# A change to a kernel

A Trainium2 kernel in raw Bass. Each change is traced through the code before it is run; then its result is given, and at the end why.

## The inputs

From the reference program:

~~~python
kernel_name = 'mk_adj_resnorm_d2_adj_r2_3a7ebd'
_drawn_inputs = setup_inputs
def setup_inputs(seed: int=0):
    np.random.seed(seed)
    _w = jnp.asarray
    def _rec_inputs():
        import jax
        import jax.numpy as jnp
        _gk = jax.random.key(seed)
        x = 7.22e-05 + 1 * jax.random.normal(jax.random.fold_in(_gk, 1), (16, 512, 128), jnp.float32)
        _a = jax.random.bernoulli(jax.random.fold_in(_gk, 2), 0.03125, (512, 512))
        _a = jnp.logical_or(_a, jnp.swapaxes(_a, -1, -2))
        _a = jnp.logical_or(_a, jnp.eye(512, dtype=bool))
        _af = _a.astype(jnp.float32)
        _af = _af * jax.random.uniform(jax.random.fold_in(_gk, 3), (512, 512), jnp.float32, 0.05, 0.000976562)
        adj = _af
        return (x, adj)
    x, adj = _rec_inputs()
    def _L0_gnn_setup():
        import jax, jax.numpy as jnp
        import numpy as np
        N_STEPS = 8
        SPATIAL_SCALE = 1.0
        key = jax.random.key(seed)
        ks = jax.random.split(key, 6)
        B, N, D = (32, 512, 128)
        x = jax.random.normal(ks[0], (B, N, D), dtype=jnp.float32)
        adj_mx = jax.random.uniform(ks[1], (N, N), dtype=jnp.float32) / N
        alpha_train = jnp.ones((N,), dtype=jnp.float32)
        w = jnp.eye(D, dtype=jnp.float32) + 0.01 * jax.random.normal(ks[2], (D, D), dtype=jnp.float32)
        d = jax.random.uniform(ks[3], (D,), dtype=jnp.float32)
        fc_in_w = jax.random.normal(ks[4], (D, D), dtype=jnp.float32) * (1.0 / np.sqrt(D))
        fc_in_b = jnp.zeros((D,), dtype=jnp.float32)
        return {'x': x, 'adj_mx': adj_mx, 'alpha_train': alpha_train, 'w': w, 'd': d, 'fc_in_w': fc_in_w, 'fc_in_b': fc_in_b, 'vt': 0}
    _L0_gnn_all = _L0_gnn_setup()
    _L0_gnn_in = {k: v for k, v in _L0_gnn_all.items() if k in ('alpha_train', 'w', 'd', 'fc_in_w', 'fc_in_b')}
    del _L0_gnn_all
    def _L1_gnn_setup():
        import jax, jax.numpy as jnp
        import numpy as np
        B, N, IN_DIM, OUT_DIM, H = (2, 2048, 128, 128, 4)
        HEAD_DIM = OUT_DIM // H
        EDGE_P = 0.01
        key = jax.random.key(seed)
        k1, k2, k3 = jax.random.split(key, 3)
        h = jax.random.normal(k1, (B, N, IN_DIM), dtype=jnp.float32)
        W = jax.random.normal(k2, (IN_DIM, 3 * OUT_DIM), dtype=jnp.float32) / np.sqrt(IN_DIM)
        adj = (jax.random.uniform(k3, (N, N)) < EDGE_P).astype(jnp.float32)
        adj = jnp.maximum(adj, jnp.eye(N, dtype=jnp.float32))
        return {'h': h, 'W': W, 'adj': adj}
    _L1_gnn_all = _L1_gnn_setup()
    _L1_gnn_in = {k: v for k, v in _L1_gnn_all.items() if k in ('W',)}
    del _L1_gnn_all
    return {'x': x, 'adj': adj, 'L0_gnn_alpha_train': _L0_gnn_in['alpha_train'], 'L0_gnn_w': _L0_gnn_in['w'], 'L0_gnn_d': _L0_gnn_in['d'], 'L0_gnn_fc_in_w': _L0_gnn_in['fc_in_w'], 'L0_gnn_fc_in_b': _L0_gnn_in['fc_in_b'], 'L1_gnn_W': _L1_gnn_in['W']}
def setup_inputs(seed=0):
    import zlib
    import numpy as np
    out = dict(_drawn_inputs(seed))
    spreads = {'L0_gnn_alpha_train': (1.0, 0.2), 'L0_gnn_fc_in_b': (0.0, 0.1)}
    factors = {}
    for name, (base, spread) in spreads.items():
        noise = np.random.default_rng([zlib.crc32(name.encode()), seed]).standard_normal(out[name].shape)
        drawn = base * np.exp(spread * noise) if base else spread * noise
        out[name] = jnp.asarray(drawn.astype(out[name].dtype))
    for name, factor in factors.items():
        out[name] = (out[name] * factor).astype(out[name].dtype)
    return out
~~~

## The kernel

This version passes the check below. Parts that the changes do not touch are left out, as marked.

~~~python
from contextlib import ExitStack
import concourse.bass as bass
from concourse import mybir
F32 = mybir.dt.float32
F32R = mybir.dt.float32r
ALU = mybir.AluOpType
ACT = mybir.ActivationFunctionType
B, N, D = 16, 512, 128
P = 128
NT = N // P
GB = 2
GD = GB * D
TU = N // GD
UPS = NT // TU
NG = B // GB
STEPS = 8
DT = 1.0 / STEPS
H = 4
HD = D // H
SCALE = HD ** -0.5
EPS = 1e-5
NEG = -1e30
SLOT = D + 2
RS = STEPS + 1
PW = 3
BLK = RS // PW
QUAD = 32
KS = 3 * HD
IPG = GB
PREP = IPG
ATT = IPG + 1
END = IPG + 2
U_X, U_Z, U_C = 0, GB, PW * GB
U_B = U_C + UPS
UPG = U_B + (BLK - 1) * UPS
EPB = UPG // 2
EVENTS = [
    ("HORNER", 0, 0), ("PV", 0, 0), ("PV", 1, 0),
    ("TR", 0, 0), ("TR", 0, 1), ("S", 1, 0), ("S", 1, 1), ("LN1A", 0, 0),
    ("HORNER", 1, 0), ("PV", 2, 0), ("PV", 3, 0),
    ("TR", 0, 2), ("TR", 0, 3), ("S", 1, 2), ("S", 1, 3), ("OT", 0, 0), ("LN1B", 0, 0),
    ("HORNER", 2, 0),
    ("TR", 1, 0), ("TR", 1, 1), ("S", 2, 0), ("S", 2, 1), ("CB", 0, 0),
    ("HORNER", 3, 0), ("X1T", 0, 0),
    ("TR", 1, 2), ("TR", 1, 3), ("S", 2, 2), ("S", 2, 3), ("LN2A", 0, 0),
    ("HORNER", 4, 0), ("Q", 1, 0), ("QL", 1, 0),
    ("TR", 2, 0), ("TR", 2, 1), ("S", 3, 0), ("S", 3, 1), ("LN2B", 0, 0),
    ("HORNER", 5, 0), ("K", 2, 0), ("KL", 2, 0),
    ("TR", 2, 2), ("TR", 2, 3), ("S", 3, 2), ("S", 3, 3),
    ("HORNER", 6, 0),
    ("TR", 3, 0), ("TR", 3, 1), ("S0", 0, 0), ("S0", 0, 1),
    ("HORNER", 7, 0), ("V", 3, 0),
    ("TR", 3, 2), ("TR", 3, 3), ("S0", 0, 2), ("S0", 0, 3),
    ("HORNER", 8, 0),
]
LATE_EVENTS = [
    ("S", 1, 0), ("S", 1, 1), ("LN1A", 0, 0), ("S", 1, 2), ("S", 1, 3),
    ("PV", 0, 0), ("PV", 1, 0), ("PV", 2, 0), ("PV", 3, 0), ("OT", 0, 0),
    ("TR", 0, 0), ("TR", 0, 1), ("TR", 0, 2), ("TR", 0, 3),
    ("S", 2, 0), ("S", 2, 1), ("LN1B", 0, 0), ("S", 2, 2), ("S", 2, 3), ("CB", 0, 0),
    ("X1T", 0, 0),
    ("TR", 1, 0), ("TR", 1, 1), ("TR", 1, 2), ("TR", 1, 3),
    ("Q", 1, 0), ("S", 3, 0), ("S", 3, 1), ("S", 3, 2), ("QL", 1, 0), ("S", 3, 3), ("K", 2, 0),
    ("LN2A", 0, 0), ("KL", 2, 0),
    ("TR", 2, 0), ("TR", 2, 1), ("TR", 2, 2), ("TR", 2, 3), ("LN2B", 0, 0),
    ("TR", 3, 0), ("TR", 3, 1), ("TR", 3, 2), ("TR", 3, 3), ("V", 3, 0),
    ("S0", 0, 0), ("S0", 0, 1), ("S0", 0, 2), ("S0", 0, 3),
    ("S0", 1, 0), ("S0", 1, 1), ("S0", 1, 2), ("S0", 1, 3),
]
HORNER = [
    [[("XT", 0)], [("XT", 1), ("Z", 0)], [("Z", 1)], [("Z", 2)], [("Z", 3)],
     [("C", 0)], [("C", 1)], [], [("BC", 0)]],
    [[], [("BM", 0)], [("BC", 1)], [("BM", 1)], [("BC", 2), ("XS", 0), ("XS", 1)], [("BM", 2)],
     [("BC", 3)], [], [("BM", 3)]],
]
PREP_KINDS = ("LN1A", "LN1B", "X1T", "Q", "QL", "K", "KL", "V", "S0")
ATT_KINDS = ("TR", "S")
END_KINDS = ("PV", "OT", "CB", "LN2A", "LN2B")
MPB = 4
def events(j, horner, prep, att, end):
    late = att and not horner
    for kind, n, i in LATE_EVENTS if late else EVENTS:
        if late and kind == "S" and n == 1 and not (prep and j == 0):
            continue
        if kind == "HORNER":
            for piece, m in HORNER[j][n] if horner else ():
                yield piece, m, 0
        elif prep and kind in PREP_KINDS or att and kind in ATT_KINDS or end and kind in END_KINDS:
            yield kind, n, i
def run_iterations(eng, iteration):
    for j in range(IPG):
        iteration(0, j, True, False, False, False)
    for j in range(IPG):
        iteration(1, j, True, True, j > 0, False)
    with eng.Fori(2, NG - 1) as g:
        for j in range(IPG):
            iteration(g, j, True, True, True, True)
    for j in range(IPG):
        iteration(NG - 1, j, True, True, True, True)
    for j in range(IPG):
        iteration(NG, j, False, True, True, True)
    iteration(NG + 1, 0, False, False, True, True)
    iteration(NG + 1, 1, False, False, False, True)
def carry_waits(eng, passed):
    eng.sem_inc(passed, 1)
def gnn_kernel(nc, x, adj, alpha, w, d, fc_w, fc_b, w_qkv, out):
    with ExitStack() as ctx:
        def sb(name, shape, dt=F32):
            return ctx.enter_context(nc.sbuf_tensor(name, shape, dt))
        def sem(name):
            return ctx.enter_context(nc.semaphore(name))
        ident = sb("ident", [P, P])
        mask = sb("mask", [P, NT, N])
        PTh = sb("PTh", [P, PW, NT, N], F32R)
        PTl = sb("PTl", [P, PW, NT, N], F32R)
        R = sb("R", [P, RS, D])
        rb = sb("rb", [P, BLK, D], F32R)
# ... lines 118 to 124 left out
        xin = sb("xin", [P, GB, NT, D])
# ... lines 126 to 133 left out
        qh = sb("qh", [P, N], F32R)
        ql = sb("ql", [P, N], F32R)
        kh = sb("kh", [P, N], F32R)
        kl = sb("kl", [P, N], F32R)
        Qs = sb("Qs", [P, H, N], F32R)
        Ks = sb("Ks", [P, H, N], F32R)
        sel = Ks[:, 0:PW, 0:P]
        spread = Ks[:, PW, 0:D]
        V = sb("V", [P, 2, NT, D])
        w_sb, wT, wdT, Qm = (x1res[:, 0, t, :] for t in range(4))
        decay_ident = x1res[:, 1, 3, :]
        bcols = bass.AP(x1res, NT * D, [list(x1res[:, 0, 0, :].ap[0]), [3 * QUAD, BLK], [1, 3 * QUAD]])
        Sm = sb("Sm", [P, 2, N])
        negmax = sb("negmax", [P, H * NT])
        E = sb("E", [P, 2, NT, N])
        ET = sb("ET", [P, H, NT, N])
        oT = sb("oT", [P, N])
        sums = sb("sums", [P, 2, H * NT])
# ... lines 152 to 157 left out
        rstd = sb("rstd", [P, 2, NT])
        minus_half = sb("minus_half", [P, NT])
        Rst = bass.AP(zT, 0, [list(zT[:, 0, 0, :].ap[0]), [(RS + 1) * SLOT, 2], [SLOT, RS + 1], [1, SLOT]])
        P_sb = E[:, 0, :, :]
        adj_sb = E[:, 1, :, :]
        Ph, Pl = (bass.AP(part, 0, [[2 * NT * GD, P], [N, NT], [1, N]]) for part in (Yh, Yl))
        def bank(name):
            return ctx.enter_context(nc.psum_tensor(name, [P, N], F32))
        psL = [bank("psL0"), bank("psL1")]
        psS = [bank("psS0"), bank("psS1")]
        psE = [bank("psE0"), bank("psE1")]
        psO = bank("psO")
        psM = bank("psM")
        R_BANKS = [psL[0], psL[1], psO]
        P_BANKS = psS + psE
        in_w = sem("in_w")
        in_adj = [sem(f"in_adj{t}") for t in range(NT)]
        in_fc = sem("in_fc")
# ... lines 176 to 182 left out
        c_vec = sem("c_vec")
# ... lines 184 to 192 left out
        pt_lo = sem("pt_lo")
# ... lines 194 to 196 left out
        bias_mm = sem("bias_mm")
        bias_hi = sem("bias_hi")
        bias_lo = sem("bias_lo")
        xin_in = sem("xin_in")
        l0_mm = sem("l0_mm")
        l0_hi = sem("l0_hi")
        l0_ev = [sem("l0_ev0"), sem("l0_ev1")]
        x_high = sem("x_high")
        x_split = sem("x_split")
# ... lines 206 to 209 left out
        m_ev = sem("m_ev")
        stacked = [sem(f"stacked{h}") for h in range(H)]
        s_mm = sem("s_mm")
        s_max = sem("s_max")
        s_exp = sem("s_exp")
        t_mm = sem("t_mm")
        t_ev = [sem("t_ev0"), sem("t_ev1")]
        o_mm = sem("o_mm")
        o_ev = sem("o_ev")
        c_mm = sem("c_mm")
# ... lines 220 to 226 left out
        C_FREE = 1
        Y_FREE = 16
        def f(ap):
            return ap.bitcast(F32)
        def e_bank(horner, i):
            return psE[i % 2] if horner else (psE + psL)[i]
        def is_last(g):
            return isinstance(g, int) and g == NG - 1
        def units(n):
            return slice(n * TU, (n + 1) * TU)
        def s_unit(a, h, i):
            return (a * H + h) * NT + i
        x_v = x.rearrange("b (t p) d -> p b t d", p=P)
# ... lines 240 to 242 left out
        def _(sp):
# ... lines 244 to 249 left out
            sp.dma_start(Rst[:, 0, 1, 0:D], fc_w).then_inc(in_fc, 16)
            sp.dma_start(Rst[:, 0, 1, D:D + 1], fc_b.rearrange("(p a) -> p a", a=1)).then_inc(in_fc, 16)
            sp.dma_start(W_sb[:, :], w_qkv).then_inc(in_qkv, 16)
            sp.dma_start(xin[:, :, :, :], x_v[:, 0:GB]).then_inc(xin_in, 16)
            def iteration(g, j, horner, prep, attend, end):
                it = g * IPG + j
                if horner and j == 0 and not is_last(g):
                    sp.wait_ge(l0_mm, UPG * g + GB)
                    sp.wait_ge(x_split, (g + 1) * GB)
                    sp.dma_start(xin[:, :, :, :], x_v[:, bass.ds((g + 1) * GB, GB)]).then_inc(xin_in, 16)
                def store():
                    sp.wait_ge(y_done, it - END + 1)
                    sp.dma_start(out_v[:, bass.ds(it - END, 1)],
                                 y[:, :, :].rearrange("p (o t) d -> p o t d", o=1)).then_inc(y_out, 16)
                def stack(dst, parts, h):
                    rows = slice(h * HD, (h + 1) * HD)
                    for r, part in enumerate(parts):
                        sp.dma_start(f(dst[r * HD:(r + 1) * HD, h, :]),
                                     f(part[rows, :])).then_inc(stacked[h], 16)
                if end and (horner or not prep):
                    store()
                if prep:
                    for h in range(H):
                        if attend:
                            sp.wait_ge(s_mm, s_unit(it - ATT, h, NT))
                        if h == 0:
                            sp.wait_ge(m_ev, MPB * (it - PREP) + 2)
                        stack(Qs, (qh, ql, qh), h)
                        if h == 0:
                            sp.wait_ge(m_ev, MPB * (it - PREP) + 3)
                        stack(Ks, (kh, kh, kl), h)
                        if not horner and h == 1:
                            store()
            run_iterations(sp, iteration)
            sp.wait_ge(y_out, 16 * B + Y_FREE)
        @block.gpsimd
        def _(pool):
            nc.gpsimd.memset(ident[:, :], 0.0).then_inc(c_ident, 1)
            pool.wait_ge(c_ident, 1)
            nc.gpsimd.affine_select(out=ident[:, :], in_=ident[:, :], compare_op=ALU.not_equal, fill=1.0,
# ... lines 290 to 303 left out
            for t in range(NT):
                pool.wait_ge(p_hi, t + 1)
                nc.gpsimd.tensor_tensor(Pl[:, t, :], P_sb[:, t, :], f(Ph[:, t, :]),
                                        ALU.subtract).then_inc(p_lo, 1)
            def low_x(g, b):
                pool.wait_ge(x_high, g * GB + b + 1)
                nc.gpsimd.tensor_tensor(Xl[:, b], xin[:, b], f(Xh[:, b]), ALU.subtract).then_inc(x_split, 1)
            for b in range(GB):
                low_x(0, b)
            def inverse_root(which, count):
                pool.wait_ge(ln[which], 3 * count + 3)
                nc.gpsimd.tensor_tensor(rstd[:, which, :], var[:, which, :], minus_half[:, :],
                                        ALU.pow).then_inc(root[which], 1)
            def iteration(g, j, horner, prep, attend, end):
                it = g * IPG + j
                if prep:
                    inverse_root(0, it - PREP)
                if end:
                    inverse_root(1, it - END)
                if prep:
                    pool.wait_ge(x1_done, it - PREP + 1)
                    if end:
                        pool.wait_ge(z_done, it - END + 1)
                    carry_waits(pool, pool_passed)
                    nc.gpsimd.tensor_copy(x1res[:, j, :, :], x1[:, :, :]).then_inc(x1_kept, 1)
                if horner and j == 1 and not is_last(g):
                    for b in range(GB):
                        low_x(g + 1, b)
            run_iterations(pool, iteration)
        @block.scalar
        def _(act):
# ... lines 335 to 339 left out
            def power_high(i, m):
                act.wait_ge(pt_mm, i * NT + m + 1)
                nc.scalar.activation(PTh[:, i, m, :], P_BANKS[m][:, :], ACT.Copy).then_inc(pt_hi, 1)
# ... lines 343 to 345 left out
            def split_x(g, b):
                if b == 0:
                    act.wait_ge(xin_in, 16 * (g + 1))
                nc.scalar.activation(Xh[:, b], xin[:, b], ACT.Copy).then_inc(x_high, 1)
# ... lines 350 to 355 left out
            for c in range(3):
                q0, q1 = 4 * c, min(4 * c + 4, RS)
                act.wait_ge(rt_mm, c + 1)
                nc.scalar.activation(R[:, q0:q1, :], R_BANKS[c][:, 0:(q1 - q0) * D].rearrange(
                    "p (q d) -> p q d", d=D), ACT.Copy).then_inc(rt_ev, 1)
            act.wait_ge(bias_mm, 2)
            nc.scalar.activation(rb[0:3 * QUAD, :, :], psM[0:3 * QUAD, 0:BLK * D].rearrange(
                "p (q d) -> p q d", d=D), ACT.Copy).then_inc(bias_hi, 1)
            def high(bank_ap, dst):
                return nc.scalar.activation(dst, bank_ap, ACT.Copy)
            def exponential(a, parity, h, i, fresh):
                s = s_unit(a, h, i)
                act.wait_ge(s_max, s + 1)
                if not fresh:
                    act.wait_ge(t_mm, s_unit(a, h - 1, 0))
                nc.scalar.activation(E[:, h % 2, i, :], Sm[:, i % 2, :], ACT.Exp, scale=-1.0,
                                     bias=negmax[:, h * NT + i:h * NT + i + 1],
                                     accum_out=sums[:, parity, h * NT + i:h * NT + i + 1]).then_inc(s_exp, 1)
            def iteration(g, j, horner, prep, attend, end):
                it = g * IPG + j
                a, p, e = it - ATT, it - PREP, it - END
                for kind, n, i in events(j, horner, prep, attend, end):
                    if kind == "XS":
                        if not is_last(g):
                            split_x(g + 1, n)
                    elif kind in ("XT", "Z"):
                        act.wait_ge(l0_mm, UPG * g + (U_Z if kind == "Z" else U_X) + n + 1)
                        power = 0 if kind == "XT" else n // GB + 1
                        nc.scalar.activation(zT[:, power, n % GB, :], psL[n % 2][:, :],
                                             ACT.Copy).then_inc(l0_ev[n % 2], 1)
                    elif kind == "C":
                        act.wait_ge(l0_mm, UPG * g + U_C + n + 1)
                        high(psL[n % 2][:, :], Yh[:, 0, units(n), :]).then_inc(l0_hi, 1)
                    elif kind == "BM":
                        act.wait_ge(l0_mm, UPG * g + U_B + n + 1)
                        if n < (BLK - 2) * UPS:
                            high(psL[n % 2][:, :], Yh[:, 1, units(n), :]).then_inc(l0_hi, 1)
                        else:
                            if not isinstance(g, int) or g > 0:
                                act.wait_ge(x1_done, g * GB)
                            nc.scalar.activation(u[:, units(n % UPS), :], psL[n % 2][:, :],
                                                 ACT.Copy).then_inc(l0_ev[n % 2], 1)
                    elif kind == "X1T":
                        act.wait_ge(m_mm, MPB * p + 1)
                        nc.scalar.activation(x1T[:, :], psM[:, :], ACT.Copy).then_inc(m_ev, 1)
                    elif kind in ("Q", "K"):
                        act.wait_ge(m_mm, MPB * p + n + 1)
                        if kind == "Q":
                            for h in range(H):
                                act.wait_ge(stacked[h], 6 * 16 * p)
                        dst = {"Q": qh, "K": kh}[kind]
                        high(psM[:, :], dst[:, :]).then_inc(m_hi, 1)
                    elif kind == "V":
                        act.wait_ge(m_mm, MPB * p + n + 1)
                        nc.scalar.activation(V[:, j, :, :], psM[:, :].rearrange("p (t d) -> p t d", d=D),
                                             ACT.Copy).then_inc(m_ev, 1)
                    elif kind == "S":
                        exponential(a, 1 - j, n, i, False)
                    elif kind == "S0":
                        exponential(p, j, n, i, not attend)
                    elif kind == "TR" and i % 2 == 0:
                        act.wait_ge(t_mm, s_unit(a, n, i) + 1)
                        nc.scalar.activation(ET[:, n, i, :], e_bank(horner, i)[:, :], ACT.Copy).then_inc(t_ev[0], 1)
                    elif kind == "OT":
                        act.wait_ge(o_mm, e + 1)
                        nc.scalar.activation(oT[:, :], psO[:, :], ACT.Copy).then_inc(o_ev, 1)
            run_iterations(act, iteration)
        @block.tensor
        def _(pe):
            mm = nc.tensor.matmul
            def repeated(ap, times):
                return bass.AP(ap.tensor, ap.offset, [list(ap.ap[0]), [0, times], list(ap.ap[-1])])
# ... lines 428 to 432 left out
            def recurrence(t):
                pe.wait_ge(rec_ev, t + 1)
                for c in range(t // 3 + 1):
                    k0, k1 = 3 * c, min(3 * c + 3, t + 1)
                    last = mm(R_BANKS[c][:, 0:(k1 - k0) * SLOT], Qm[:, :],
                              Rst[:, t % 2, 1 + k0:1 + k1, :], start=True, stop=True)
                last.then_inc(rec_mm, 1)
# ... lines 440 to 485 left out
            for q in range(BLK):
                last = mm(psM[0:3 * QUAD, q * D:(q + 1) * D], bcols[:, q, :], ident[:, :], start=True, stop=True)
            last.then_inc(bias_mm, 1)
            pe.wait_ge(in_qkv, 16)
            pe.wait_ge(rt_ev, 3)
            def next_unit(g, index):
                if not isinstance(g, int) or g > 0 or index >= 2:
                    pe.wait_ge(l0_ev[index % 2], EPB * g + index // 2)
            def coefficients(bank_ap, block, n, alone):
                for t in range(TU):
                    nodes = slice((n * TU + t) * P, (n * TU + t + 1) * P)
                    mm(bank_ap[:, t * GD:(t + 1) * GD], Wst[0:3 * QUAD, nodes],
                       repeated(rb[0:3 * QUAD, block, :], GB), start=t == 0, stop=False)
                    for b in range(GB):
                        for i in range(PW):
                            last = mm(bank_ap[:, (t * GB + b) * D:(t * GB + b + 1) * D],
                                      zT[:, i, b, nodes], R[:, block * PW + i, :], start=False,
                                      stop=alone and t == TU - 1 and b == GB - 1 and i == PW - 1)
                return last
            def powers_of_x(g, n):
                index, power_, b = U_Z + n, n // GB, n % GB
                next_unit(g, index)
                if power_ == 0:
                    pe.wait_ge(x_split, g * GB + b + 1)
                for k in range(NT):
                    mm(psL[n % 2][:, :], Xh[:, b, k, :], PTh[:, power_, k, :], start=k == 0, stop=False)
                    mm(psL[n % 2][:, :], Xh[:, b, k, :], PTl[:, power_, k, :], start=False, stop=False)
                    last = mm(psL[n % 2][:, :], Xl[:, b, k, :], PTh[:, power_, k, :],
                              start=False, stop=k == NT - 1)
                last.then_inc(l0_mm, 1)
            def join(g, n):
                step, m = n // UPS, n % UPS
                if isinstance(g, int) and g == 0:
                    pe.wait_ge(pt_lo, PW * NT)
                for k in range(NT):
                    if m == 0 and k == TU:
                        pe.wait_ge(l0_ev[1], EPB * g + (U_B + n) // 2)
                    for t in range(TU):
                        nodes = slice((m * TU + t) * P, (m * TU + t + 1) * P)
                        out_ap = psL[n % 2][:, t * GD:(t + 1) * GD]
                        mm(out_ap, PTh[:, PW - 1, k, nodes], Yh[:, step, k, :], start=False, stop=False)
                        mm(out_ap, PTh[:, PW - 1, k, nodes], Yl[:, step, k, :], start=False, stop=False)
                        last = mm(out_ap, PTl[:, PW - 1, k, nodes], Yh[:, step, k, :],
                                  start=False, stop=(k == NT - 1 and t == TU - 1))
                last.then_inc(l0_mm, 1)
            def scores(a, h, i, fresh):
                s = s_unit(a, h, i)
                if i == 0:
                    pe.wait_ge(stacked[h], 6 * 16 * (a + 1))
                if not fresh or i >= 2:
                    pe.wait_ge(s_max, s - 1)
                mm(psS[i % 2][:, :], Qs[0:KS, h, i * P:(i + 1) * P], Ks[0:KS, h, :],
                   start=True, stop=True).then_inc(s_mm, 1)
            def iteration(g, j, horner, prep, attend, end):
                it = g * IPG + j
                a, p, e = it - ATT, it - PREP, it - END
                for kind, n, i in events(j, horner, prep, attend, end):
# ... lines 543 to 573 left out
                    elif kind == "V":
                        cols = slice(2 * D, 3 * D)
                        for t in range(NT):
                            nodes = slice(t * P, (t + 1) * P)
                            last = mm(psM[:, nodes], x1T[:, nodes], W_sb[:, cols], start=True, stop=True)
                        last.then_inc(m_mm, 1)
                    elif kind == "S":
                        scores(a, n, i, False)
                    elif kind == "S0":
                        scores(p, n, i, not attend)
                    elif kind == "TR":
                        r = s_unit(a, n, i)
                        if i == 0:
                            pe.wait_ge(s_exp, s_unit(a, n, NT))
                        evacuated = (a * H + n) * (NT // 2) + i // 2
                        if not horner and not (g == NG and j == 0 and n == 0):
                            pe.wait_ge(t_ev[i % 2], evacuated - 1)
                        elif not horner and i >= 2:
                            pe.wait_ge(l0_ev[i % 2], EPB * NG)
                        elif not isinstance(evacuated, int) or evacuated > 0:
                            pe.wait_ge(t_ev[i % 2], evacuated)
                        for t in range(NT):
                            last = nc.tensor.transpose(e_bank(horner, i)[:, t * P:(t + 1) * P],
                                                       E[:, n % 2, t, i * P:(i + 1) * P], ident[:, :])
                        last.then_inc(t_mm, 1)
                    elif kind == "PV":
                        if n == 0:
                            for part_ev in t_ev:
                                pe.wait_ge(part_ev, H * NT // 2 * (e + 1))
                            pe.wait_ge(c_ev, e + C_FREE)
                            pe.wait_ge(m_ev, MPB * (e + 1))
                        for h in range(H):
                            rows = slice(h * HD, (h + 1) * HD)
# ... lines 607 to 618 left out
        def _(dve):
            V_ = nc.vector
# ... lines 621 to 639 left out
            def recurrence(t):
                old, new = t % 2, (t + 1) % 2
                dve.wait_ge(rec_mm, t + 1)
                dve.wait_ge(rec_ev, t + 1)
                for c in range(t // 3 + 1):
                    k0, k1 = 3 * c, min(3 * c + 3, t + 1)
                    V_.tensor_tensor(Rst[:, new, 1 + k0:1 + k1, :],
                                     R_BANKS[c][:, 0:(k1 - k0) * SLOT].rearrange("p (k s) -> p k s", s=SLOT),
                                     Rst[:, old, k0:k1, :], ALU.add)
                V_.tensor_copy(Rst[:, new, 2 + t, :], Rst[:, old, 1 + t, :]).then_inc(rec_ev, 1)
            def power_low(i, m):
                dve.wait_ge(pt_hi, i * NT + m + 1)
                V_.tensor_tensor(PTl[:, i, m, :], P_BANKS[m][:, :], f(PTh[:, i, m, :]),
                                 ALU.subtract).then_inc(pt_lo, 1)
# ... lines 654 to 686 left out
            V_.tensor_tensor(rb[2 * QUAD:3 * QUAD, :, :], psM[2 * QUAD:3 * QUAD, 0:BLK * D].rearrange(
                "p (q d) -> p q d", d=D), f(rb[2 * QUAD:3 * QUAD, :, :]), ALU.subtract).then_inc(bias_lo, 1)
            dve.wait_ge(c_pool, 9)
            V_.tensor_scalar(mask[:, :, :], adj_sb, 0.0, NEG, ALU.is_equal, ALU.mult).then_inc(c_vec, 1)
            dve.wait_ge(c_vec, 5)
            dve.wait_ge(rt_ev, 3)
            V_.memset(y[:, :, :], 0.0).then_inc(y_out, Y_FREE)
            V_.memset(negmax[:, :], 0.0).then_inc(c_ev, C_FREE)
            def low(bank_ap, hi, dst):
                return V_.tensor_tensor(dst, bank_ap, f(hi), ALU.subtract)
            def moments(which, count, src):
                s = ln[which]
                for t in range(NT):
                    ins = V_.bn_stats(stats[:, which, t, :], src(t))
                ins.then_inc(s, 1)
                dve.wait_ge(s, 3 * count + 1)
                carry_waits(dve, dve_passed)
                for t in range(NT):
                    ins = V_.bn_aggr(mv[:, which, t, :], stats[:, which, t, :])
                ins.then_inc(s, 1)
                dve.wait_ge(s, 3 * count + 2)
                V_.tensor_scalar(var[:, which, :], mv[:, which, :, 1], EPS, None, ALU.add).then_inc(s, 1)
            def normalise(which, count, src, dst):
                dve.wait_ge(root[which], count + 1)
                for t in range(NT):
                    ins = V_.tensor_scalar(dst(t), src(t), mv[:, which, t, 0:1],
                                           rstd[:, which, t:t + 1], ALU.subtract, ALU.mult)
                return ins
            def maximum(a, h, i, fresh):
                s = s_unit(a, h, i)
                at = h * NT + i
                dve.wait_ge(s_mm, s + 1)
                if not fresh or i >= 2:
                    dve.wait_ge(s_exp, s - 1)
                carry_waits(dve, dve_passed)
                V_.tensor_tensor_reduce(out=Sm[:, i % 2, :], in0=psS[i % 2][:, :], in1=mask[:, i, :],
                                        scale=-SCALE, scalar=3e38, op0=ALU.add, op1=ALU.min,
                                        accum_out=negmax[:, at:at + 1]).then_inc(s_max, 1)
            def iteration(g, j, horner, prep, attend, end):
                it = g * IPG + j
                a, p, e = it - ATT, it - PREP, it - END
                for kind, n, i in events(j, horner, prep, attend, end):
                    if kind == "C" or kind == "BM" and n < (BLK - 2) * UPS:
                        number = n if kind == "C" else UPS + n
                        dve.wait_ge(l0_hi, (BLK - 1) * UPS * g + number + 1)
                        low(psL[n % 2][:, :], Yh[:, number // UPS, units(n), :],
                            Yl[:, number // UPS, units(n), :]).then_inc(l0_ev[n % 2], 1)
                    elif kind == "LN1A":
                        for bank_ev in l0_ev:
                            dve.wait_ge(bank_ev, EPB * g)
                        moments(0, p, lambda t: u[:, t, j * D:(j + 1) * D])
                    elif kind == "LN1B":
                        dve.wait_ge(x1_kept, p)
                        normalise(0, p, lambda t: u[:, t, j * D:(j + 1) * D],
                                  lambda t: x1[:, t, :]).then_inc(x1_done, 1)
                    elif kind in ("QL", "KL"):
                        dve.wait_ge(m_hi, (MPB - 2) * p + n)
                        h_, l_ = {"QL": (qh, ql), "KL": (kh, kl)}[kind]
                        low(psM[:, :], h_[:, :], l_[:, :]).then_inc(m_ev, 1)
                    elif kind == "S":
                        maximum(a, n, i, False)
                    elif kind == "S0":
                        maximum(p, n, i, not attend)
                    elif kind == "TR" and i % 2 == 1:
                        dve.wait_ge(t_mm, s_unit(a, n, i) + 1)
                        V_.tensor_copy(ET[:, n, i, :], e_bank(horner, i)[:, :]).then_inc(t_ev[1], 1)
                    elif kind == "CB":
                        V_.reciprocal(rec[:, :], sums[:, j, :]).then_inc(r_done, 1)
                        dve.wait_ge(c_mm, e + 1)
                        dve.wait_ge(r_done, 6 + e + 1)
                        r_b = bass.AP(rec, 0, [list(rec[:, :].ap[0]), [1, NT], [NT, H], [0, HD]])
                        V_.tensor_tensor(
                            att[:, :, :].rearrange("p t (h d) -> p t h d", h=H),
                            psO[:, :].rearrange("p (t h d) -> p t h d", h=H, d=HD),
                            r_b, ALU.mult).then_inc(c_ev, 1)
                    elif kind == "LN2A":
                        dve.wait_ge(x1_kept, e + 1)
                        dve.wait_ge(c_ev, e + 1 + C_FREE)
                        V_.tensor_tensor(att[:, :, :], att[:, :, :], x1res[:, j, :, :], ALU.add).then_inc(z_done, 1)
                        dve.wait_ge(z_done, e + 1)
                        moments(1, e, lambda t: att[:, t, :])
                    elif kind == "LN2B":
                        dve.wait_ge(y_out, 16 * e + Y_FREE)
                        normalise(1, e, lambda t: att[:, t, :], lambda t: y[:, t, :]).then_inc(y_done, 1)
            run_iterations(dve, iteration)
_INS = ["x", "adj", "L0_gnn_alpha_train", "L0_gnn_w", "L0_gnn_d", "L0_gnn_fc_in_w", "L0_gnn_fc_in_b", "L1_gnn_W"]
def kernel(**inputs):
# ... lines 774 to 779 left out
    for name in _INS:
        a = _np.ascontiguousarray(inputs[name])
        arrays[f"in_{name}_dram"] = a
        args.append(nc.dram_tensor(f"in_{name}_dram", a.shape, _mybir.dt.from_np(a.dtype), kind="ExternalInput").ap())
    args.append(nc.dram_tensor("out_0_dram", (B, N, D), _mybir.dt.float32, kind="ExternalOutput").ap())
# ... lines 785 to 788 left out
~~~

## The check

Each version is built for the chip and then run in the instruction-level simulator with its race detector on. The run must end, and the outputs must be finite and agree with the reference within bounds. A version can fail by a data race, a semaphore race, a deadlock, NaN or inf, wrong values, a read of memory that it has not written, or a refusal by the build. The simulator fills memory that was never written with NaN and refuses most reads of bytes that still belong to an earlier tile.

## Change 1, to the kernel above

~~~diff
--- before.py
+++ after.py
@@ -26,6 +26,7 @@
 BLK = RS // PW
 QUAD = 32
 KS = 3 * HD
+KT = KS + 2
 IPG = GB
 PREP = IPG
 ATT = IPG + 1
@@ -36,36 +37,33 @@
 EPB = UPG // 2
 EVENTS = [
     ("HORNER", 0, 0), ("PV", 0, 0), ("PV", 1, 0),
-    ("TR", 0, 0), ("TR", 0, 1), ("S", 1, 0), ("S", 1, 1), ("LN1A", 0, 0),
+    ("S", 1, 0), ("MT", 0, 0), ("S", 1, 1), ("LN1A", 0, 0),
     ("HORNER", 1, 0), ("PV", 2, 0), ("PV", 3, 0),
-    ("TR", 0, 2), ("TR", 0, 3), ("S", 1, 2), ("S", 1, 3), ("OT", 0, 0), ("LN1B", 0, 0),
+    ("S", 1, 2), ("S", 1, 3), ("OT", 0, 0), ("LN1B", 0, 0),
     ("HORNER", 2, 0),
-    ("TR", 1, 0), ("TR", 1, 1), ("S", 2, 0), ("S", 2, 1), ("CB", 0, 0),
+    ("ST", 0, 0), ("ST", 0, 1), ("S", 2, 0), ("MT", 1, 0), ("S", 2, 1), ("CB", 0, 0),
     ("HORNER", 3, 0), ("X1T", 0, 0),
-    ("TR", 1, 2), ("TR", 1, 3), ("S", 2, 2), ("S", 2, 3), ("LN2A", 0, 0),
+    ("ST", 0, 2), ("ST", 0, 3), ("S", 2, 2), ("S", 2, 3), ("LN2A", 0, 0),
     ("HORNER", 4, 0), ("Q", 1, 0), ("QL", 1, 0),
-    ("TR", 2, 0), ("TR", 2, 1), ("S", 3, 0), ("S", 3, 1), ("LN2B", 0, 0),
-    ("HORNER", 5, 0), ("K", 2, 0), ("KL", 2, 0),
-    ("TR", 2, 2), ("TR", 2, 3), ("S", 3, 2), ("S", 3, 3),
-    ("HORNER", 6, 0),
-    ("TR", 3, 0), ("TR", 3, 1), ("S0", 0, 0), ("S0", 0, 1),
-    ("HORNER", 7, 0), ("V", 3, 0),
-    ("TR", 3, 2), ("TR", 3, 3), ("S0", 0, 2), ("S0", 0, 3),
-    ("HORNER", 8, 0),
+    ("ST", 1, 0), ("ST", 1, 1), ("S", 3, 0), ("MT", 2, 0), ("S", 3, 1), ("LN2B", 0, 0),
+    ("HORNER", 5, 0), ("K", 2, 0), ("KL", 2, 0), ("STK", 0, 0), ("STK", 1, 0),
+    ("ST", 1, 2), ("ST", 1, 3), ("S", 3, 2), ("S", 3, 3),
+    ("HORNER", 6, 0), ("ST", 2, 0), ("ST", 2, 1), ("MT", 3, 0), ("S0", 0, 0), ("ST", 2, 2), ("ST", 2, 3),
+    ("HORNER", 7, 0), ("V", 3, 0), ("STK", 2, 0),
+    ("S0", 0, 1), ("S0", 0, 2), ("S0", 0, 3), ("ST", 3, 0), ("ST", 3, 1),
+    ("HORNER", 8, 0), ("ST", 3, 2), ("ST", 3, 3), ("STK", 3, 0),
 ]
 LATE_EVENTS = [
-    ("S", 1, 0), ("S", 1, 1), ("LN1A", 0, 0), ("S", 1, 2), ("S", 1, 3),
-    ("PV", 0, 0), ("PV", 1, 0), ("PV", 2, 0), ("PV", 3, 0), ("OT", 0, 0),
-    ("TR", 0, 0), ("TR", 0, 1), ("TR", 0, 2), ("TR", 0, 3),
-    ("S", 2, 0), ("S", 2, 1), ("LN1B", 0, 0), ("S", 2, 2), ("S", 2, 3), ("CB", 0, 0),
-    ("X1T", 0, 0),
-    ("TR", 1, 0), ("TR", 1, 1), ("TR", 1, 2), ("TR", 1, 3),
-    ("Q", 1, 0), ("S", 3, 0), ("S", 3, 1), ("S", 3, 2), ("QL", 1, 0), ("S", 3, 3), ("K", 2, 0),
-    ("LN2A", 0, 0), ("KL", 2, 0),
-    ("TR", 2, 0), ("TR", 2, 1), ("TR", 2, 2), ("TR", 2, 3), ("LN2B", 0, 0),
-    ("TR", 3, 0), ("TR", 3, 1), ("TR", 3, 2), ("TR", 3, 3), ("V", 3, 0),
-    ("S0", 0, 0), ("S0", 0, 1), ("S0", 0, 2), ("S0", 0, 3),
-    ("S0", 1, 0), ("S0", 1, 1), ("S0", 1, 2), ("S0", 1, 3),
+    ("S", 1, 0), ("S", 1, 1), ("LN1A", 0, 0), ("S", 1, 2), ("S", 1, 3), ("MT", 0, 0),
+    ("PV", 0, 0), ("PV", 1, 0), ("PV", 2, 0), ("PV", 3, 0), ("OT", 0, 0), ("LN1B", 0, 0),
+    ("S", 2, 0), ("MT", 1, 0), ("ST", 0, 0), ("ST", 0, 1), ("S", 2, 1), ("CB", 0, 0),
+    ("ST", 0, 2), ("ST", 0, 3), ("S", 2, 2), ("S", 2, 3), ("X1T", 0, 0),
+    ("ST", 1, 0), ("ST", 1, 1), ("S", 3, 0), ("MT", 2, 0), ("S", 3, 1), ("Q", 1, 0), ("LN2A", 0, 0),
+    ("ST", 1, 2), ("ST", 1, 3), ("QL", 1, 0), ("S", 3, 2), ("S", 3, 3), ("K", 2, 0), ("LN2B", 0, 0), ("KL", 2, 0),
+    ("STK", 0, 0), ("STK", 1, 0), ("MT", 3, 0),
+    ("ST", 2, 0), ("ST", 2, 1), ("ST", 2, 2), ("ST", 2, 3), ("V", 3, 0), ("STK", 2, 0),
+    ("S0", 0, 0), ("S0", 0, 1), ("ST", 3, 0), ("ST", 3, 1), ("S0", 0, 2), ("S0", 0, 3), ("ST", 3, 2), ("ST", 3, 3),
+    ("STK", 3, 0), ("S0", 1, 0), ("S0", 1, 1), ("S0", 1, 2), ("S0", 1, 3),
 ]
 HORNER = [
     [[("XT", 0)], [("XT", 1), ("Z", 0)], [("Z", 1)], [("Z", 2)], [("Z", 3)],
@@ -73,8 +71,8 @@
     [[], [("BM", 0)], [("BC", 1)], [("BM", 1)], [("BC", 2), ("XS", 0), ("XS", 1)], [("BM", 2)],
      [("BC", 3)], [], [("BM", 3)]],
 ]
-PREP_KINDS = ("LN1A", "LN1B", "X1T", "Q", "QL", "K", "KL", "V", "S0")
-ATT_KINDS = ("TR", "S")
+PREP_KINDS = ("LN1A", "LN1B", "X1T", "Q", "QL", "K", "KL", "V", "STK", "S0")
+ATT_KINDS = ("S", "MT", "ST")
 END_KINDS = ("PV", "OT", "CB", "LN2A", "LN2B")
 MPB = 4
 def events(j, horner, prep, att, end):
@@ -111,6 +109,7 @@
             return ctx.enter_context(nc.semaphore(name))
         ident = sb("ident", [P, P])
         mask = sb("mask", [P, NT, N])
+        maskT = sb("maskT", [P, NT, N])
         PTh = sb("PTh", [P, PW, NT, N], F32R)
         PTl = sb("PTl", [P, PW, NT, N], F32R)
         R = sb("R", [P, RS, D])
@@ -145,7 +144,8 @@
         bcols = bass.AP(x1res, NT * D, [list(x1res[:, 0, 0, :].ap[0]), [3 * QUAD, BLK], [1, 3 * QUAD]])
         Sm = sb("Sm", [P, 2, N])
         negmax = sb("negmax", [P, H * NT])
-        E = sb("E", [P, 2, NT, N])
+        Mh = sb("Mh", [NT, 2, P], F32R)
+        Ml = sb("Ml", [NT, 2, P], F32R)
         ET = sb("ET", [P, H, NT, N])
         oT = sb("oT", [P, N])
         sums = sb("sums", [P, 2, H * NT])
@@ -158,18 +158,19 @@
         rstd = sb("rstd", [P, 2, NT])
         minus_half = sb("minus_half", [P, NT])
         Rst = bass.AP(zT, 0, [list(zT[:, 0, 0, :].ap[0]), [(RS + 1) * SLOT, 2], [SLOT, RS + 1], [1, SLOT]])
-        P_sb = E[:, 0, :, :]
-        adj_sb = E[:, 1, :, :]
+        P_sb = ET[:, 0, :, :]
+        adj_sb = ET[:, 1, :, :]
         Ph, Pl = (bass.AP(part, 0, [[2 * NT * GD, P], [N, NT], [1, N]]) for part in (Yh, Yl))
         def bank(name):
             return ctx.enter_context(nc.psum_tensor(name, [P, N], F32))
         psL = [bank("psL0"), bank("psL1")]
         psS = [bank("psS0"), bank("psS1")]
-        psE = [bank("psE0"), bank("psE1")]
+        psT = [bank("psT0"), bank("psT1")]
         psO = bank("psO")
         psM = bank("psM")
         R_BANKS = [psL[0], psL[1], psO]
-        P_BANKS = psS + psE
+        P_BANKS = psS + psT
+        m_bank = psS[1]
         in_w = sem("in_w")
         in_adj = [sem(f"in_adj{t}") for t in range(NT)]
         in_fc = sem("in_fc")
@@ -212,8 +213,15 @@
         s_mm = sem("s_mm")
         s_max = sem("s_max")
         s_exp = sem("s_exp")
-        t_mm = sem("t_mm")
-        t_ev = [sem("t_ev0"), sem("t_ev1")]
+        mt_mm = sem("mt_mm")
+        mt_hi = sem("mt_hi")
+        mt_lo = sem("mt_lo")
+        mt_in = [sem(f"mt_in{h}") for h in range(H)]
+        a_mm = sem("a_mm")
+        ones_in = sem("ones_in")
+        st_mm = sem("st_mm")
+        st_add = sem("st_add")
+        st_exp = sem("st_exp")
         o_mm = sem("o_mm")
         o_ev = sem("o_ev")
         c_mm = sem("c_mm")
@@ -228,8 +236,6 @@
         Y_FREE = 16
         def f(ap):
             return ap.bitcast(F32)
-        def e_bank(horner, i):
-            return psE[i % 2] if horner else (psE + psL)[i]
         def is_last(g):
             return isinstance(g, int) and g == NG - 1
         def units(n):
@@ -253,10 +259,7 @@
             sp.dma_start(xin[:, :, :, :], x_v[:, 0:GB]).then_inc(xin_in, 16)
             def iteration(g, j, horner, prep, attend, end):
                 it = g * IPG + j
-                if horner and j == 0 and not is_last(g):
-                    sp.wait_ge(l0_mm, UPG * g + GB)
-                    sp.wait_ge(x_split, (g + 1) * GB)
-                    sp.dma_start(xin[:, :, :, :], x_v[:, bass.ds((g + 1) * GB, GB)]).then_inc(xin_in, 16)
+                a, p = it - ATT, it - PREP
                 def store():
                     sp.wait_ge(y_done, it - END + 1)
                     sp.dma_start(out_v[:, bass.ds(it - END, 1)],
@@ -266,20 +269,24 @@
                     for r, part in enumerate(parts):
                         sp.dma_start(f(dst[r * HD:(r + 1) * HD, h, :]),
                                      f(part[rows, :])).then_inc(stacked[h], 16)
-                if end and (horner or not prep):
-                    store()
-                if prep:
-                    for h in range(H):
+                for kind, n, i in events(j, horner, prep, attend, end):
+                    if kind == "Z" and n == 1 and not is_last(g):
+                        sp.wait_ge(l0_mm, UPG * g + GB)
+                        sp.wait_ge(x_split, (g + 1) * GB)
+                        sp.dma_start(xin[:, :, :, :], x_v[:, bass.ds((g + 1) * GB, GB)]).then_inc(xin_in, 16)
+                    elif kind == "MT":
+                        sp.wait_ge(mt_lo, a * H + n + 1)
+                        for row, part in enumerate((Mh, Ml)):
+                            sp.dma_start(f(Qs[KS + row:KS + row + 1, n, :]), f(part[:, n % 2, :])).then_inc(mt_in[n], 16)
+                    elif kind == "STK":
                         if attend:
-                            sp.wait_ge(s_mm, s_unit(it - ATT, h, NT))
-                        if h == 0:
-                            sp.wait_ge(m_ev, MPB * (it - PREP) + 2)
-                        stack(Qs, (qh, ql, qh), h)
-                        if h == 0:
-                            sp.wait_ge(m_ev, MPB * (it - PREP) + 3)
-                        stack(Ks, (kh, kh, kl), h)
-                        if not horner and h == 1:
-                            store()
+                            sp.wait_ge(st_mm, s_unit(a, n, NT))
+                        if n == 0:
+                            sp.wait_ge(m_ev, MPB * p + 3)
+                        stack(Qs, (qh, ql, qh), n)
+                        stack(Ks, (kh, kh, kl), n)
+                    elif kind == "LN2B":
+                        store()
             run_iterations(sp, iteration)
             sp.wait_ge(y_out, 16 * B + Y_FREE)
         @block.gpsimd
@@ -305,6 +312,9 @@
                 pool.wait_ge(p_hi, t + 1)
                 nc.gpsimd.tensor_tensor(Pl[:, t, :], P_sb[:, t, :], f(Ph[:, t, :]),
                                         ALU.subtract).then_inc(p_lo, 1)
+            pool.wait_ge(bias_mm, 1)
+            nc.gpsimd.memset(f(Ks[KS:KT, :, :]), 1.0).then_inc(ones_in, 1)
+            pool.wait_ge(ones_in, 1)
             def low_x(g, b):
                 pool.wait_ge(x_high, g * GB + b + 1)
                 nc.gpsimd.tensor_tensor(Xl[:, b], xin[:, b], f(Xh[:, b]), ALU.subtract).then_inc(x_split, 1)
@@ -363,12 +373,9 @@
                 "p (q d) -> p q d", d=D), ACT.Copy).then_inc(bias_hi, 1)
             def high(bank_ap, dst):
                 return nc.scalar.activation(dst, bank_ap, ACT.Copy)
-            def exponential(a, parity, h, i, fresh):
-                s = s_unit(a, h, i)
-                act.wait_ge(s_max, s + 1)
-                if not fresh:
-                    act.wait_ge(t_mm, s_unit(a, h - 1, 0))
-                nc.scalar.activation(E[:, h % 2, i, :], Sm[:, i % 2, :], ACT.Exp, scale=-1.0,
+            def exponential(a, parity, h, i):
+                act.wait_ge(s_max, s_unit(a, h, i) + 1)
+                nc.scalar.activation(Sm[:, i % 2, :], Sm[:, i % 2, :], ACT.Exp, scale=-1.0,
                                      bias=negmax[:, h * NT + i:h * NT + i + 1],
                                      accum_out=sums[:, parity, h * NT + i:h * NT + i + 1]).then_inc(s_exp, 1)
             def iteration(g, j, horner, prep, attend, end):
@@ -410,12 +417,21 @@
                         nc.scalar.activation(V[:, j, :, :], psM[:, :].rearrange("p (t d) -> p t d", d=D),
                                              ACT.Copy).then_inc(m_ev, 1)
                     elif kind == "S":
-                        exponential(a, 1 - j, n, i, False)
+                        exponential(a, 1 - j, n, i)
                     elif kind == "S0":
-                        exponential(p, j, n, i, not attend)
-                    elif kind == "TR" and i % 2 == 0:
-                        act.wait_ge(t_mm, s_unit(a, n, i) + 1)
-                        nc.scalar.activation(ET[:, n, i, :], e_bank(horner, i)[:, :], ACT.Copy).then_inc(t_ev[0], 1)
+                        exponential(p, j, n, i)
+                    elif kind == "MT":
+                        act.wait_ge(mt_mm, a * H + n + 1)
+                        if n < 2:
+                            for m_in in mt_in[2:]:
+                                act.wait_ge(m_in, 32 * a)
+                        else:
+                            act.wait_ge(mt_in[n - 2], 32 * (a + 1))
+                        nc.scalar.activation(Mh[:, n % 2, :], m_bank[0:NT, 0:P], ACT.Copy,
+                                             scale=1 / SCALE).then_inc(mt_hi, 1)
+                    elif kind == "ST":
+                        act.wait_ge(st_add, s_unit(a, n, i) + 1)
+                        nc.scalar.activation(ET[:, n, i, :], ET[:, n, i, :], ACT.Exp, scale=SCALE).then_inc(st_exp, 1)
                     elif kind == "OT":
                         act.wait_ge(o_mm, e + 1)
                         nc.scalar.activation(oT[:, :], psO[:, :], ACT.Copy).then_inc(o_ev, 1)
@@ -486,6 +502,12 @@
             for q in range(BLK):
                 last = mm(psM[0:3 * QUAD, q * D:(q + 1) * D], bcols[:, q, :], ident[:, :], start=True, stop=True)
             last.then_inc(bias_mm, 1)
+            pe.wait_ge(pt_lo, PW * NT)
+            for m in range(NT):
+                for t in range(NT):
+                    last = nc.tensor.transpose(P_BANKS[m][:, t * P:(t + 1) * P],
+                                               adj_sb[:, t, m * P:(m + 1) * P], ident[:, :])
+                last.then_inc(a_mm, 1)
             pe.wait_ge(in_qkv, 16)
             pe.wait_ge(rt_ev, 3)
             def next_unit(g, index):
@@ -515,8 +537,6 @@
                 last.then_inc(l0_mm, 1)
             def join(g, n):
                 step, m = n // UPS, n % UPS
-                if isinstance(g, int) and g == 0:
-                    pe.wait_ge(pt_lo, PW * NT)
                 for k in range(NT):
                     if m == 0 and k == TU:
                         pe.wait_ge(l0_ev[1], EPB * g + (U_B + n) // 2)
@@ -528,14 +548,27 @@
                         last = mm(out_ap, PTl[:, PW - 1, k, nodes], Yh[:, step, k, :],
                                   start=False, stop=(k == NT - 1 and t == TU - 1))
                 last.then_inc(l0_mm, 1)
-            def scores(a, h, i, fresh):
+            def scores(a, h, i, fresh, rows_taken):
                 s = s_unit(a, h, i)
                 if i == 0:
                     pe.wait_ge(stacked[h], 6 * 16 * (a + 1))
+                    if isinstance(a, int) and a == 0 and h == 0:
+                        pe.wait_ge(c_vec, 5 + NT)
+                        pe.wait_ge(ones_in, 1)
+                if i == 1 and (not isinstance(rows_taken, int) or rows_taken > 0):
+                    pe.wait_ge(mt_lo, rows_taken)
                 if not fresh or i >= 2:
                     pe.wait_ge(s_max, s - 1)
                 mm(psS[i % 2][:, :], Qs[0:KS, h, i * P:(i + 1) * P], Ks[0:KS, h, :],
                    start=True, stop=True).then_inc(s_mm, 1)
+            def transposed_scores(a, h, t):
+                s = s_unit(a, h, t)
+                if t == 0:
+                    pe.wait_ge(mt_in[h], 32 * (a + 1))
+                if t >= 2 or not isinstance(s, int) or s >= 2:
+                    pe.wait_ge(st_add, s - 1)
+                mm(psT[t % 2][:, :], Ks[0:KT, h, t * P:(t + 1) * P], Qs[0:KT, h, :],
+                   start=True, stop=True).then_inc(st_mm, 1)
             def iteration(g, j, horner, prep, attend, end):
                 it = g * IPG + j
                 a, p, e = it - ATT, it - PREP, it - END
@@ -578,28 +611,18 @@
                             last = mm(psM[:, nodes], x1T[:, nodes], W_sb[:, cols], start=True, stop=True)
                         last.then_inc(m_mm, 1)
                     elif kind == "S":
-                        scores(a, n, i, False)
+                        scores(a, n, i, False, a * H + (0 if n == 1 and not horner else n))
                     elif kind == "S0":
-                        scores(p, n, i, not attend)
-                    elif kind == "TR":
-                        r = s_unit(a, n, i)
-                        if i == 0:
-                            pe.wait_ge(s_exp, s_unit(a, n, NT))
-                        evacuated = (a * H + n) * (NT // 2) + i // 2
-                        if not horner and not (g == NG and j == 0 and n == 0):
-                            pe.wait_ge(t_ev[i % 2], evacuated - 1)
-                        elif not horner and i >= 2:
-                            pe.wait_ge(l0_ev[i % 2], EPB * NG)
-                        elif not isinstance(evacuated, int) or evacuated > 0:
-                            pe.wait_ge(t_ev[i % 2], evacuated)
-                        for t in range(NT):
-                            last = nc.tensor.transpose(e_bank(horner, i)[:, t * P:(t + 1) * P],
-                                                       E[:, n % 2, t, i * P:(i + 1) * P], ident[:, :])
-                        last.then_inc(t_mm, 1)
+                        scores(p, n, i, not attend, p * H)
+                    elif kind == "MT":
+                        pe.wait_ge(s_max, s_unit(a, 1 if n == 0 and not horner else n, NT))
+                        nc.tensor.transpose(m_bank[0:NT, 0:P], negmax[:, n * NT:(n + 1) * NT],
+                                            ident[:, :]).then_inc(mt_mm, 1)
+                    elif kind == "ST":
+                        transposed_scores(a, n, i)
                     elif kind == "PV":
                         if n == 0:
-                            for part_ev in t_ev:
-                                pe.wait_ge(part_ev, H * NT // 2 * (e + 1))
+                            pe.wait_ge(st_exp, s_unit(e, H, 0))
                             pe.wait_ge(c_ev, e + C_FREE)
                             pe.wait_ge(m_ev, MPB * (e + 1))
                         for h in range(H):
@@ -688,7 +711,10 @@
                 "p (q d) -> p q d", d=D), f(rb[2 * QUAD:3 * QUAD, :, :]), ALU.subtract).then_inc(bias_lo, 1)
             dve.wait_ge(c_pool, 9)
             V_.tensor_scalar(mask[:, :, :], adj_sb, 0.0, NEG, ALU.is_equal, ALU.mult).then_inc(c_vec, 1)
-            dve.wait_ge(c_vec, 5)
+            for m in range(NT):
+                dve.wait_ge(a_mm, m + 1)
+                V_.tensor_scalar(maskT[:, m, :], P_BANKS[m][:, :], 0.0, NEG, ALU.is_equal, ALU.mult).then_inc(c_vec, 1)
+            dve.wait_ge(c_vec, 5 + NT)
             dve.wait_ge(rt_ev, 3)
             V_.memset(y[:, :, :], 0.0).then_inc(y_out, Y_FREE)
             V_.memset(negmax[:, :], 0.0).then_inc(c_ev, C_FREE)
@@ -747,9 +773,16 @@
                         maximum(a, n, i, False)
                     elif kind == "S0":
                         maximum(p, n, i, not attend)
-                    elif kind == "TR" and i % 2 == 1:
-                        dve.wait_ge(t_mm, s_unit(a, n, i) + 1)
-                        V_.tensor_copy(ET[:, n, i, :], e_bank(horner, i)[:, :]).then_inc(t_ev[1], 1)
+                    elif kind == "MT":
+                        dve.wait_ge(mt_hi, a * H + n + 1)
+                        V_.scalar_tensor_tensor(out=Ml[:, n % 2, :], in0=m_bank[0:NT, 0:P], scalar=1 / SCALE,
+                                                in1=f(Mh[:, n % 2, :]), op0=ALU.mult,
+                                                op1=ALU.subtract).then_inc(mt_lo, 1)
+                    elif kind == "ST":
+                        if n == 0 and i == 0 and (not isinstance(a, int) or a > 0):
+                            dve.wait_ge(o_mm, a)
+                        dve.wait_ge(st_mm, s_unit(a, n, i) + 1)
+                        V_.tensor_tensor(ET[:, n, i, :], psT[i % 2][:, :], maskT[:, i, :], ALU.add).then_inc(st_add, 1)
                     elif kind == "CB":
                         V_.reciprocal(rec[:, :], sums[:, j, :]).then_inc(r_done, 1)
                         dve.wait_ge(c_mm, e + 1)
~~~

### Trace

1. Hunks, in order.
 - Constants: `KT = KS + 2` = 98. `EVENTS` and `LATE_EVENTS` lose TR and gain MT, ST, STK.
 - Buffers: `maskT` (8 KiB per partition), `Mh`, `Ml` [4,2,128] are added and `E` (16 KiB) goes. `P_sb` and `adj_sb` move to `ET[:,0]` and `ET[:,1]`.
 - PSUM: `psE` is renamed `psT`, and `m_bank = psS[1]`.
 - Semaphores: `mt_mm/mt_hi/mt_lo/mt_in`, `a_mm`, `ones_in`, `st_mm/st_add/st_exp` replace `t_mm/t_ev`.
 - SP: event-driven loads, row DMAs into `Qs[96:98]`, stacking at STK, store at LN2B.
 - Pool: memset of `Ks[96:98]`.
 - ACT: `Sm` exponentiated in place; MT writes `Mh`; ST exponentiates `ET`.
 - PE: adjacency transposes; `scores` gains `rows_taken`; `transposed_scores`; MT transpose.
 - DVE: `maskT`; MT writes `Ml`; ST adds the mask.

2. Arithmetic. `negmax` is the minimum of `-SCALE*(S+mask)`, that is -SCALE·max. `Mh` takes it times `1/SCALE`, giving -max, and `Ml` the remainder. Ks rows 96 and 97 are 1.0, so the 98-row matmul gives K·Q - max with keys on partitions. `ALU.add` with `maskT` and Exp at `scale=SCALE` give the old probability. Transposing `adj_sb[:, t, m*P:(m+1)*P]` puts key tile m on partitions and queries on columns, matching `ET[:, n, i, :]`. The values agree.

3. Setup. PE waits `pt_lo` 12 before overwriting `P_BANKS`; DVE increments it after its last bank read, and ACT's reads precede through `pt_hi`. `maskT` waits `a_mm, m + 1`. The first scores wait `c_vec, 5 + NT` = 9, so `psS` and `psT` are read before reuse. Memory shrinks overall. The setup users of `sel` and `spread` are left out; the memset has `bias_mm, 1` in front of it.

4. Operands. `scalar_tensor_tensor` has one PSUM input and one SBUF input, within the one-PSUM-input limit. The row DMA pairs a [1,512] destination with a [4,128] source: equal counts, in query order. The Trainium skill does not say whether the builder demands equal shapes, so this stays a small risk.

5. Row buffers. Is `Mh` slot 0 rewritten while a DMA reads it? For n=0, ACT waits `mt_in[2]` and `mt_in[3]` at 32a; for n=2 it waits `mt_in[0]` at 32(a+1). Each head receives two DMAs of 16, so full counts are used. DVE's `Ml` follows `mt_hi`. Closed by those waits. `Qs`/`Ks` restacking waits `st_mm` at `s_unit(a, n, NT)`, and the next row DMA follows on SP.

6. `ET` and `Sm`. `ET` for a new `a` waits `o_mm, a`; within a batch the `n` slices are separate. `maximum` waits `s_exp, s - 1`, which covers the unit that used `Sm[i % 2]` two units earlier. `transposed_scores` waits `st_add, s - 1` for its alternate bank. PV waits `st_exp` 16(e+1).

7. `m_bank` in the horner order. PE issues S(1,0), MT 0, S(1,1). MT 0 waits `s_max` at `s_unit(a,0,4)`, so `psS[1]` has been read. S(1,1) waits `mt_lo` at `a*H + 1`, so both MT 0 readers have finished. Heads 1 and 2 repeat this with S(2,1) and S(3,1), and MT 3 is followed by S0(0,1) with `p*H` = 4(a+1). Middle trips in `Fori` are ordered.

8. `m_bank` in the late order, g = NG = 8, j = 0: it = 16, a = 13, e = 12. PE issues S(1,0..3), MT 0, PV 0..3, S(2,0), MT 1, ST(0,0). MT 0 waits `s_max` at `s_unit(13,1,4)` = (52+1)·4+4 = 216. Its transpose fills `psS[1][0:4,0:128]`. ACT copies that to `Mh`, then DVE reads the same bytes: `in0=m_bank[0:NT, 0:P]`, and only then increments `mt_lo` to 53.

9. Does anything hold MT 1 until that DVE read is over? MT 1 waits `s_max` at `s_unit(a, n, NT)` with n=1: again 216. DVE reaches 216 at S(1,3), which stands before MT 0 in its own order. The wait is therefore already met when DVE has not begun the MT 0 read.

10. Other routes to PE before MT 1.
 - S(2,0) is i=0, so it has no `mt_lo` wait; it waits `stacked[2]`, raised by an earlier iteration's STK, and `s_max` at s-1 = 215, below 216.
 - PV 0 waits `st_exp`, `c_ev` and `m_ev` for e=12, all reached by earlier iterations.
 - Any PE lines for OT are left out. Its printed producer is ACT's `o_ev`, which comes after ACT's MT 0 copy, so it can order the ACT read but not the DVE read. ACT does not wait on `mt_lo` there.
 - ST(0,0) waits `mt_in[0]`, which SP raises after `mt_lo` 53, but it stands after MT 1 on PE.
 - S(2,1) waits `mt_lo` 54, also after MT 1.

 No printed wait therefore orders the DVE read of MT 0 before the PE write of MT 1 on the same four partitions and 128 columns.

11. Is the special case meant to cover this? `1 if n == 0 and not horner else n` and `0 if n == 1 and not horner else n` handle MT 0 moving behind S(1,3). In the horner order it was S(1,1) that stood between MT 0 and MT 1 with the `mt_lo` wait; in the late order no i=1 score lies between them. The same gap recurs at it = 17, and at 18, where j = 0 has `att` and `end` set. The Trainium skill's PSUM page says the hardware does not arbitrate a TensorE write against a VectorE read in one bank and quadrant, and that such accesses must be semaphore-guarded by bank and quadrant.

12. Other late pairs. MT 2 waits `s_max` at `s_unit(a,2,4)`, which DVE reaches after its MT 1. MT 3 waits head 3's maxima, after MT 2. The next batch's MT 0 waits head 1's maxima, after MT 3 on DVE. Only the 0-to-1 pair is open.

13. Deadlock. SP's late order puts MT 0, MT 1, MT 2, then the LN2B store, STK 0, STK 1, MT 3. Each wait names work that PE and DVE list ahead of anything needing SP's later DMAs; for example STK 1 needs ST(1,3), which needs only MT 1's rows. In the steady order STK 1 waits for ST(1,3) and MT 3's DMA follows, needed in that batch only by ST 3. No cycle appears.

14. Weighing. Values, counts and space hold. The missing order between DVE's `Ml` read and the next PE transpose into `psS[1]` in the late iterations exists on every schedule as an unordered pair, even if the PV work in between usually makes it late. The left-out PE lines and the row-DMA shapes are the remaining uncertainty. The forecast is a data race on a PSUM bank in the closing iterations.

Verdict before the run: it fails with a data race (chance of passing: 14 in 100).

### Result

The version failed with a data race.

~~~text
PsumBankConflict: PSUM bank conflict (core 0): PE WRITE(psS1) and the earlier Activation READ(psS1) both use PSUM bank 3, partitions 0-31, and nothing orders them: the earlier instruction is Activation instruction #679 and engine PE is only synchronized with Activation instructions through #676.
Prior Instruction I-1480 : ACT Activation wait:S[mt_in3]>=416 out=[dt.float32r@Mh_set:[[256, 4], [1, 128]]] in=[dt.float32@psS1_set:[[512, 4], [1, 128]], 0, 5.65685424949238, 0] func=ActivationFunctionType.Copy  update:S[mt_hi]++1
Current Instruction I-3779 :  PE Matmult wait:S[s_max]>=216 out=[dt.float32@psS1_set:[[512, 4], [1, 128]]] in=[dt.float32@ident_set:[[128, 128], [1, 128]], dt.float32@negmax_set+4:[[16, 128], [1, 4]]] start_tensor_calc=True stop_tensor_calc=True is_transpose=True tile_size=(128, 32) tile_position=(0, 0)  update:S[mt_mm]++1
~~~

## Trying a fix

Step 9 found this missing order, recurring per step 11. `negmax_set+4` and `s_max` 216 identify MT 1 at a = 13; `mt_in3` 416 is 32·13, MT 0's ACT wait. The message names step 10's ACT read instead of DVE's; PE needs `mt_lo` 53 before MT 1.

~~~diff
--- before.py
+++ after.py
@@ -617,4 +617,6 @@
                     elif kind == "MT":
                         pe.wait_ge(s_max, s_unit(a, 1 if n == 0 and not horner else n, NT))
+                        if n == 1 and not horner:
+                            pe.wait_ge(mt_lo, a * H + 1)
                         nc.tensor.transpose(m_bank[0:NT, 0:P], negmax[:, n * NT:(n + 1) * NT],
                                             ident[:, :]).then_inc(mt_mm, 1)
~~~

DVE raises `mt_lo` after its MT 0 read, which itself follows ACT's `mt_hi`, so one wait orders both readers before the MT 1 transpose. The counts are 53, 57 and 61. DVE and ACT reach MT 0 without needing MT 1, so no cycle arises. Later pairs hold through `s_max` and the i=1 waits. The remaining risk is a fault in the closing iterations or wrong values that the early stop hid. Chance of passing: 88 in 100.

The patched version passed the check.

The pass confirms that one `mt_lo` wait orders both readers of MT 0 before the next transpose, and that the early stop hid no second fault that the check reports; the patched version was not run on a chip. The patch cures the fault and keeps the whole change. It gives up only the unsafe overlap of MT 1's transpose with those reads.

## Why change 1 failed

The deciding rule is on the Trainium skill's PSUM page: accesses by two engines to one bank and quadrant must be semaphore-guarded. Before the change `psS[1]` held only scores in these iterations, and `scores` waited `s_max` for its one reader, while the transposes used other banks, with waits on `t_ev` and, at their first use of `psL`, on `l0_ev`.

That page measures a TensorE write against a ScalarE read as a `PSUM_COLLISION` with wrong data, so on a chip the values could come out wrong if the two overlap; no chip run is shown here.

The trace in hindsight. Steps 8, 9 and 11 decided it, and their numbers recount correctly.

Step 10 is false where it says of OT "so it can order the ACT read but not the DVE read". The run shows that nothing ordered the ACT read either. That clause rested on PE lines that are left out.

Step 4's doubt about the row DMA's shapes is settled for this check by the patched version, which keeps those lines.

To carry over. When a PSUM bank gets a second use, check in every event order that each later write to the same bank and quadrant is ordered after every reader of the earlier data, directly or through other waits. A wait whose value can be met before those reads does not order it.
